# A change to a kernel

A Trainium2 kernel in raw Bass. Each change is traced through the code before it is run; then its result is given, and at the end why.

## The inputs

From the reference program:

~~~python
kernel_name = 'mk_vit_tower_postln_d1_tok_img1024_r4_6b3ebd'
~~~

The reference program's inputs, by name, type and shape:

~~~text
x: float32 [16, 3, 96, 96]
L0_tok_W_lin: float32 [256, 768]
L0_tok_b_lin: float32 [256]
L0_tok_class_token: float32 [1, 1, 256]
L0_tok_position_embeddings: float32 [1, 37, 256]
L0_attn_Wq: float32 [256, 1024]
L0_attn_Wk: float32 [256, 1024]
L0_attn_Wv: float32 [256, 512]
L0_attn_Wa: float32 [256, 8]
L0_attn_Wb: float32 [256, 8]
L0_attn_Wg: float32 [256, 512]
L0_attn_Wo: float32 [512, 256]
L0_attn_A_log: float32 [8]
L0_attn_dt_bias: float32 [8]
L0_attn_conv_q: float32 [1024, 4]
L0_attn_conv_k: float32 [1024, 4]
L0_attn_conv_v: float32 [512, 4]
L0_attn_o_norm_w: float32 [64]
L0_ffn_weight_q: int8 [256, 256]
L0_ffn_weight_scale: float32 [256]
L0_ffn_bias: float32 [256]
~~~

## The kernel

This version passes the check below. Parts that the changes do not touch are left out, as marked.

~~~python
from contextlib import ExitStack
import numpy as np
import concourse.bass as bass
from concourse import mybir
F32 = mybir.dt.float32
BF16 = mybir.dt.bfloat16
I8 = mybir.dt.int8
I32 = mybir.dt.int32
ALU = mybir.AluOpType
ACT = mybir.ActivationFunctionType
AX = mybir.AxisListType
P = 128
NSEQ, T, TP = 16, 37, 40
NT = NSEQ * TP
SPT = 3
TT = SPT * TP
NTILE = -(-NSEQ // SPT)
NTP = NTILE * TT
D = 256
DC = D // P
NF = 6
NPATCH = T - 1
H, KD, VD = 8, 128, 64
NPAIR = H // 2
KS = 4
BL = 10
NB = TP // BL
HSEQ = NSEQ // 2
HTOK = HSEQ * T
HALF = SPT * TT
EPS_NORM2 = 1e-12
EPS_RMS = 1e-5
EPS_LN = 1e-5
EPS_Q = 1e-6
MAGIC = 12582912.0
NR = (BL - 1) * (BL - 1)
TRI = 2 * BL
C_ID = 0
C_IDB = C_ID + P
C_ME = C_IDB + NT
C_MD = C_ME + NT
C_BO = C_MD + NT
C_LOC = C_BO + TT
C_TI = C_LOC + BL
C_END = C_TI + 2 * NTILE * BL
PART = 32
KPART = 2 * PART + H
LN_STEPS = 2 * SPT + 1
Q_STEPS = SPT + 2
def tiles_of(half):
    return [(n, min(TT, NT - n * TT), (n - half * SPT) * TT) for n in range(half * SPT, (half + 1) * SPT)]
ZEROED = 2 + 2 * 5 + 2 + 4 + 4
def first(pair):
    return isinstance(pair, int) and pair == 0
def last(pair):
    return isinstance(pair, int) and pair == NPAIR - 1
def rows_of(n):
    return min(TT, NT - n * TT)
def vit_layer(nc, xT, wlin, wq, wk, wv, wg, wab, wo, pos, vecs, taps, adt, onw, consts, sels, wffn, fvec, out):
    with ExitStack() as ctx:
        def sb(name, shape, dt=F32):
            return ctx.enter_context(nc.sbuf_tensor(name, shape, dt))
        def bank(name, dt=F32):
            return ctx.enter_context(nc.psum_tensor(name, [P, 2048 // mybir.dt.size(dt)], dt))
        def sem(name):
            return ctx.enter_context(nc.semaphore(name))
# ... lines 67 to 79 left out
        wo_sb = sb("wo_sb", [P, NPAIR, D])
# ... lines 81 to 84 left out
        hT = sb("hT", [P, DC, NTP])
# ... lines 86 to 96 left out
        parts = sb("parts", [KPART, NT], BF16)
        sel32 = sb("sel32", [KPART, H * TT])
        sel = sb("sel", [KPART, H * TT], BF16)
        XPW = KS - 1 + NT
        xp = [sb(f"xp{c}", [P, XPW]) for c in range(5)]
        conv = [sb(f"conv{c}", [P, NT]) for c in range(5)]
        kqv = [sb(n, [P, NTP]) for n in ("kTa", "kTb", "qTa", "qTb", "vT")]
        kT, qT, vT = kqv[0:2], kqv[2:4], kqv[4]
        qsq = [sb(f"qsq{h}", [P, NTP]) for h in range(2)]
        gate = sb("gate", [TT, NTILE, 2 * VD])
        n2 = sb("n2", [TT, 2 * NTILE])
        n2r = sb("n2r", [TT, 2 * NTILE])
        rk2 = sb("rk2", [TT, 2 * NTILE])
        cs = sb("cs", [TT, 2 * NTILE])
        eq = sb("eq", [TT, NPAIR * 2 * NTILE])
        kn = sb("kn", [TT, 2 * NTILE])
        half_c = sb("half_c", [TT, 2 * NTILE])
        mhalf_c = sb("mhalf_c", [TT, 2 * NTILE])
        dec = [sb(f"dec{h}", [TT, NT]) for h in range(2)]
        Xf = [sb(f"Xf{h}", [TT, NT]) for h in range(2)]
        Xd = [sb(f"Xd{h}", [TT, NTP]) for h in range(2)]
        EMs = sb("EMs", [TT, 2, 2, NTP])
        EM = [EMs[:, h, :, :] for h in range(2)]
# ... lines 120 to 128 left out
        ZP = [ZPs[:, h, :, :, :] for h in range(2)]
        R = sb("R", [TT, NTILE, 2, VD])
# ... lines 131 to 137 left out
        OT = sb("OT", [P, NPAIR * NTP])
# ... lines 139 to 141 left out
        def tiles_in(flat, j=0):
            return flat[0:TT, j * NTILE * D:(j + 1) * NTILE * D].rearrange("p (n d) -> p n d", d=D)
# ... lines 144 to 163 left out
        ident = cst[:, C_ID:C_ID + P]
# ... lines 165 to 171 left out
        PA = [bank("PA0"), bank("PA1")]
        PS = [bank("PS0"), bank("PS1")]
        PR = ctx.enter_context(nc.psum_tensor("PR", [P, 2, 512], F32))
        PRF = PR[:, :, :].rearrange("p b n -> p (b n)")
        PQ = NTILE * NR
        PYV = ctx.enter_context(nc.psum_tensor("PYV", [P, 2, 512], F32))
        PY = [PYV[:, 0, :], PYV[:, 1, :]]
        def in_group(banks, n):
            i = n % SPT
            return banks[i // 2][0:TT, (i % 2) * D:(i % 2 + 1) * D]
        PX = [in_group(PA, n) if n < SPT else in_group((PR[:, 0, :], PR[:, 1, :]), n) for n in range(NTILE)]
        PF = [in_group(PY, n) for n in range(NTILE)]
        PQT = [PS[n // SPT][:, :].bitcast(BF16)[:, (n % SPT) * DC * TT:(n % SPT + 1) * DC * TT]
# ... lines 185 to 215 left out
        scores_read = sem("scores_read")
# ... lines 217 to 227 left out
        zp_copied = sem("zp_copied")
# ... lines 229 to 231 left out
        gate_silu = sem("gate_silu")
        osq_done = sem("osq_done")
        o_step = sem("o_step")
        og_made = sem("og_made")
        onrm_made = sem("onrm_made")
        ogn_made = sem("ogn_made")
        otrans_done = sem("otrans_done")
        ot_copied = sem("ot_copied")
        wo_ready = sem("wo_ready")
# ... lines 241 to 261 left out
        def _(sp):
# ... lines 263 to 267 left out
            with sp.Fori(1, NPAIR) as q:
                sp.wait_ge(proj_done, q * 10 - 10 + 4)
                sp.dma_start(wk_sb[:, :, :], wk[bass.ds(q, 1)].rearrange("a p c n -> (a p) c n")).then_inc(wk_loaded, 16)
                sp.wait_ge(proj_done, q * 10 - 10 + 8)
                sp.dma_start(wq_sb[:, :, :], wq[bass.ds(q, 1)].rearrange("a p c n -> (a p) c n")).then_inc(wq_loaded, 16)
                sp.wait_ge(proj_done, q * 10)
                sp.dma_start(wv_sb[:, :, :], wv[bass.ds(q, 1)].rearrange("a p c n -> (a p) c n")).then_inc(wv_loaded, 16)
            tiled = out[0:NT // TT * TT, :].rearrange("(n p) d -> p n d", p=TT)
            sp.wait_ge(res_made, SPT)
# ... lines 277 to 283 left out
        def _(gp):
            gp.memset(hT[:, :, :], 0.0).then_inc(zeroed, 1)
            gp.memset(OT[:, :].rearrange("p (k t) -> p k t", t=NTP)[:, :, NT:], 0.0).then_inc(zeroed, 1)
            for c in range(5):
                gp.memset(xp[c][:, :], 0.0).then_inc(zeroed, 1)
# ... lines 289 to 300 left out
            def off_diagonal(h, v):
                gp.wait_ge(scores_read, v * 8 + 2 * h + 2)
                gp.tensor_tensor(EM[h][:, 0, 0:NT], Xf[h][:, :], mask_e, ALU.mult).then_inc(et_made, 1)
            def k_norm(v):
                gp.wait_ge(blk_step, v * 6 + 3)
                gp.tensor_tensor(kn[:, :], n2[:, :], half_c[:, :], ALU.pow).then_inc(kn_made, 1)
            def o_scale(h, u):
                gp.wait_ge(o_step, u * 4 + 2 * h + 2)
                gp.tensor_tensor(onrm[h][:, :], omean[h][:, :], mhalf_c[:, 0:NTILE], ALU.pow).then_inc(onrm_made, 1)
                gp.wait_ge(onrm_made, u * 2 + h + 1)
                gp.wait_ge(og_made, u * 2 + h + 1)
                gp.tensor_tensor(ogn[:, :, h, :], og[h][:, :, :],
                                 onrm[h][:, :].unsqueeze(2).broadcast_to([TT, NTILE, VD]),
                                 ALU.mult).then_inc(ogn_made, 1)
            def body(u, v):
                if v is not None:
                    off_diagonal(0, v)
                    off_diagonal(1, v)
                    k_norm(v)
                if u is not None:
                    o_scale(0, u)
                    o_scale(1, u)
# ... lines 323 to 327 left out
            def deviation(g, norm):
                step, rs, made = ((ln1_step, rs1, rs1_made), (ln2_step, rs2, rs2_made))[norm]
                gp.wait_ge(step, (g + 1) * LN_STEPS)
                gp.tensor_tensor(rs[:, g * SPT:(g + 1) * SPT], ve[:, norm, g * SPT:(g + 1) * SPT],
                                 mhalf_c[:, 0:SPT], ALU.pow).then_inc(made, 1)
            def with_bias(n):
                gp.wait_ge(h1_made, n + 1)
                gp.tensor_tensor(h1b[:, n, :], h1[:, n, :], fv_sb[:, 1, :], ALU.add).then_inc(h1b_made, 1)
# ... lines 336 to 342 left out
        def _(act):
# ... lines 344 to 351 left out
            act.dma_start(wv_sb[:, :, :], wv[0]).then_inc(wv_loaded, 16)
            act.dma_start(wo_sb[:, :, :], wo).then_inc(tail_loaded, 16)
            act.dma_start(wf8[:, :], wffn).then_inc(tail_loaded, 16)
            act.dma_start(fv_sb[:, :, :], fvec.unsqueeze(0).broadcast_to([TT, 2, D])).then_inc(tail_loaded, 16)
            act.dma_start(onw_sb[:, :], onw).then_inc(tail_loaded, 16)
            def copy_xp(c, half, w):
                act.wait_ge(proj_done, w * 10 + 2 * c + half + 1)
                if not first(w):
                    act.wait_ge(conv_tap[c], w * 3)
                dst = xp[c][:, KS - 1:XPW].rearrange("p (n t) -> p n t", t=TP)
                act.activation(dst[:, half * HSEQ:(half + 1) * HSEQ, 0:T],
                               PA[half][:, 0:HTOK].rearrange("p (n t) -> p n t", t=T),
                               ACT.Copy).then_inc(xp_copied, 1)
            def tap0(c, w):
                act.wait_ge(xp_copied, w * 10 + 2 * c + 2)
                if not first(w):
                    act.wait_ge(silu_done[c], w)
                act.activation(conv[c][:, 0:NT], xp[c][:, 0:NT], ACT.Copy,
                               scale=tap_sb[:, bass.ds(w * (5 * KS) + c * KS, 1)]).then_inc(conv0_made[c], 1)
            def silu(c, w):
                act.wait_ge(conv_tap[c], w * 3 + 3)
                if not first(w):
                    if c < 4:
                        act.wait_ge(scores_done, w * 8 - 2 + 2 * (c % 2))
                    else:
                        act.wait_ge(vtrans_done, w * 2)
                act.activation(kqv[c][:, 0:NT], conv[c][:, 0:NT], ACT.Silu).then_inc(silu_done[c], 1)
            def square_q(h, v):
                act.wait_ge(silu_done[2 + h], v + 1)
                if not first(v):
                    act.wait_ge(qnorm_done, v)
                act.activation(qsq[h][:, 0:NT], qT[h][:, 0:NT], ACT.Square).then_inc(sq_done, 1)
            def gate_half(half, u):
                act.wait_ge(gate_done, u * 2 + half + 1)
                if last(u):
                    act.wait_ge(og_made, u * 2)
                act.activation(gate[:, half * SPT:(half + 1) * SPT, :],
                               PA[half][0:TT, 0:SPT * 2 * VD].rearrange("p (n v) -> p n v", v=2 * VD),
                               ACT.Silu).then_inc(gate_silu, 1)
            def copy_zp(h, j, u):
                act.wait_ge(zp_done, u * 6 + 3 * h + j + 1)
                act.activation(ZP[h][:, 2 * j:2 * j + 2, :, :].rearrange("p n m t -> p (n m t)"),
                               PS[(3 * h + j) % 2][0:TT, 0:4 * TT], ACT.Copy).then_inc(zp_copied, 1)
            def square_o(h, u):
                act.wait_ge(solve_done, u * 8 + 6 + h + 1)
                act.activation(osq[h][:, :, :].rearrange("p n v -> p (n v)"), PY[h][0:TT, 0:NTILE * VD],
                               ACT.Square).then_inc(osq_done, 1)
            def copy_ot(half, u):
                act.wait_ge(otrans_done, u * 2 + half + 1)
                n = HALF if half == 0 else NT - HALF
                act.activation(OT[:, bass.ds(u * NTP + half * HALF, n)], (PS if last(u) else PA)[half][:, 0:n],
                               ACT.Copy).then_inc(ot_copied, 1)
            act.wait_ge(small_loaded, 16 * 5)
            act.activation(expA[:, :], adt_sb[:, 0:1], ACT.Exp).then_inc(alpha_act, 1)
            act.wait_ge(zeroed, ZEROED)
            copy_xp(0, 0, 0)
            copy_xp(0, 1, 0)
            tap0(0, 0)
            act.wait_ge(alphaz_done, 2)
            for j in range(2):
# ... lines 412 to 435 left out
            def body(u, v, w):
                U, V, W = u is not None, v is not None, w is not None
                if W: copy_xp(0, 0, w)
                if U: copy_zp(0, 0, u)
                if U: copy_zp(0, 1, u)
                if W: copy_xp(0, 1, w)
                if U: copy_zp(0, 2, u)
                if U: copy_zp(1, 0, u)
                if V: silu(2, v)
                if U: copy_zp(1, 1, u)
                if U: copy_zp(1, 2, u)
                if U and not W: gate_half(0, u)
                if U and not W: gate_half(1, u)
                if V: square_q(0, v)
                if W: tap0(0, w)
                if V: silu(3, v)
                if W: copy_xp(1, 0, w)
                if V: square_q(1, v)
                if W: copy_xp(1, 1, w)
                if V: silu(4, v)
                if W: tap0(1, w)
                if W: copy_xp(2, 0, w)
                if W: copy_xp(2, 1, w)
                if W: tap0(2, w)
                if U: square_o(0, u)
                if U: square_o(1, u)
                if U and W: gate_half(0, u)
                if U and W: gate_half(1, u)
                if W: silu(0, w)
                if W: copy_xp(3, 0, w)
                if W: copy_xp(3, 1, w)
                if W: tap0(3, w)
                if W: silu(1, w)
                if W: copy_xp(4, 0, w)
                if W: copy_xp(4, 1, w)
                if U and not W: gate_half(0, v)
                if U and not W: gate_half(1, v)
                if U: copy_ot(0, u)
                if U: copy_ot(1, u)
                if W: tap0(4, w)
            body(None, 0, 1)
            with act.Fori(0, NPAIR - 2) as p:
                body(p, p + 1, p + 2)
            body(NPAIR - 2, NPAIR - 1, None)
            for h in range(2):
                for j in range(3):
# ... lines 482 to 485 left out
            copy_ot(1, NPAIR - 1)
            def norm1(n):
                act.wait_ge(nm1_made, n // SPT + 1)
                act.activation(h1[:, n, :], PX[n], ACT.Identity, bias=nm1[:, n:n + 1],
                               scale=rs1[:, n:n + 1]).then_inc(h1_made, 1)
            def rounded(n):
                act.wait_ge(q_step, (n // SPT + 1) * Q_STEPS)
                act.activation(hr[:, n, :], h1[:, n, :], ACT.Copy, bias=MAGIC, scale=rqs[:, n:n + 1]).then_inc(hr_made, 1)
            def integers(n):
                act.wait_ge(hr_made, n + 1)
                act.activation(hq[:, n, :], hr[:, n, :], ACT.Copy, bias=-MAGIC).then_inc(hq_made, 1)
            def norm2(n):
                act.wait_ge(nmr_made, n // SPT + 1)
                act.activation(res[:, n, :], x2[:, n, :], ACT.Identity, bias=nmr[:, n:n + 1],
                               scale=rs2[:, n:n + 1]).then_inc(res_made, 1)
            for n in range(SPT):
                norm1(n)
            for g in range(2):
                t = g * SPT
                rounded(t)
                rounded(t + 1)
                integers(t)
                rounded(t + 2)
                integers(t + 1)
                integers(t + 2)
                if g == 0:
                    for n in range(SPT, NTILE):
                        norm1(n)
            for n in range(NTILE):
                norm2(n)
        @block.vector
        def _(dve):
            dve.wait_ge(small_loaded, 16 * 5)
            for m in range(DC):
                dve.tensor_scalar(posb[:, m, :], pos_sb[:, m, 1:T], vec_sb[:, 0, m:m + 1], None, ALU.add).then_inc(h_step, 1)
            dve.tensor_tensor(clsp[:, :], vec_sb[:, 1, :], pos_sb[:, :, 0], ALU.add).then_inc(h_step, 1)
            dve.wait_ge(zeroed, ZEROED)
            dve.wait_ge(h_step, 3)
            hv = hT[:, :, 0:NT].rearrange("p c (n t) -> p c n t", t=TP)
            for m in range(DC):
                dve.tensor_copy(hv[:, m, :, 0], clsp[:, m:m + 1].broadcast_to([P, NSEQ])).then_inc(h_step, 1)
# ... lines 527 to 535 left out
            def tap(c, j, w):
                if j == 1:
                    dve.wait_ge(conv0_made[c], w + 1)
                else:
                    dve.wait_ge(conv_tap[c], w * 3 + j - 1)
                dve.scalar_tensor_tensor(conv[c][:, 0:NT], xp[c][:, j:j + NT],
                                         tap_sb[:, bass.ds(w * (5 * KS) + c * KS + j, 1)],
                                         conv[c][:, 0:NT], ALU.mult, ALU.add).then_inc(conv_tap[c], 1)
            def taps(c, w):
                for j in range(1, KS):
                    tap(c, j, w)
            dve.wait_ge(alpha_act, 1)
            dve.tensor_scalar(negA[:, :], expA[:, :], -1.0, None, ALU.mult).then_inc(alpha_dve, 1)
            dve.wait_ge(alpha_act, 3)
            for j in range(2):
# ... lines 551 to 556 left out
            dve.wait_ge(beta_dve, 2)
            dve.tensor_scalar(beta[:, :, :].rearrange("p n h -> p (n h)"), rbeta[:, :], 2.0, None, ALU.mult).then_inc(beta_dve, 1)
            taps(0, 0)
            dve.wait_ge(alpha_act, 5)
# ... lines 561 to 577 left out
            def scan(h, v):
                dve.wait_ge(spread_a_done, v * 2 + h + 1)
                if not first(v):
                    dve.wait_ge(scores_read, v * 8)
                dve.tensor_tensor_scan(dec[h][:, :], PRF[0:TT, 0:NT], idb, 0.0,
                                       ALU.mult, ALU.add).then_inc(decay_scanned, 1)
            def a_half(h, half, v):
                n = HALF if half == 0 else NT - HALF
                k = 2 * h + half
                dve.wait_ge(decay_scanned, v * 2 + h + 1)
                dve.wait_ge(scores_done, v * 8 + k + 1)
                dve.tensor_tensor(Xf[h][:, half * HALF:half * HALF + n], PS[k % 2][0:TT, 0:n],
                                  dec[h][:, half * HALF:half * HALF + n], ALU.mult).then_inc(scores_read, 1)
            def own_block(h, v):
                dve.wait_ge(scores_read, v * 8 + 2 * h + 2)
                dve.tensor_tensor(Xd[h][:, 0:NT], Xf[h][:, :], mask_d, ALU.mult).then_inc(xd_made, 1)
            def gather(h, v):
                dve.wait_ge(xd_made, v * 2 + h + 1)
                dve.tensor_reduce(xg[:, h, :, :], Xd[h][:, :].rearrange("p (n b m) -> p n m b", b=SPT * NB, m=BL),
                                  AX.X, ALU.add).then_inc(xg_made, 1)
            def m_half(h, half, v):
                n = HALF if half == 0 else NT - HALF
                k = 4 + 2 * h + half
                dve.wait_ge(scores_done, v * 8 + k + 1)
                dve.tensor_tensor(EM[h][:, 1, half * HALF:half * HALF + n], PS[k % 2][0:TT, 0:n],
                                  dec[h][:, half * HALF:half * HALF + n], ALU.mult).then_inc(scores_read, 1)
            def block_scales(v):
                b = v * 6
                dve.wait_ge(xg_made, v * 2 + 2)
                dve.tensor_tensor(xgd[:, :, :], xg[:, :, :, :].rearrange("p h n m -> p (h n) m"),
                                  place.unsqueeze(1).broadcast_to([TT, 2 * NTILE, BL]), ALU.mult).then_inc(blk_step, 1)
                dve.wait_ge(blk_step, b + 1)
                dve.tensor_reduce(n2r[:, :], xgd[:, :, :], AX.X, ALU.add).then_inc(blk_step, 1)
# ... lines 611 to 615 left out
                dve.tensor_tensor(cs[:, :].rearrange("p (h n) -> p h n", h=2), rk2[:, :].rearrange("p (h n) -> p h n", h=2),
                                  beta[:, :, bass.ds(v * 2, 2)].rearrange("p n h -> p h n"), ALU.mult).then_inc(blk_step, 1)
                dve.wait_ge(blk_step, b + 5)
                dve.tensor_tensor(xgc[:, :, :, :].rearrange("p h n m -> p (h n) m"),
                                  xg[:, :, :, :].rearrange("p h n m -> p (h n) m"),
                                  cs[:, :].unsqueeze(2).broadcast_to([TT, 2 * NTILE, BL]), ALU.mult).then_inc(blk_step, 1)
            def q_norm(v):
                dve.wait_ge(qnorm_done, v + 1)
                dve.tensor_scalar(eq[:, bass.ds(v * (2 * NTILE), 2 * NTILE)], PR[0:TT, 1, PQ:PQ + 2 * NTILE],
                                  EPS_NORM2, EPS_RMS, ALU.max, ALU.mult).then_inc(eq_made, 1)
            def spread(h, v):
                dve.wait_ge(blk_step, v * 6 + 6)
                dve.tensor_tensor(spr[h][:, :].rearrange("p (n m u) -> p n m u", m=BL - 1, u=BL - 1),
                                  xgc[:, h, :, 1:BL].unsqueeze(3).broadcast_to([TT, NTILE, BL - 1, BL - 1]),
                                  place[:, 0:BL - 1].unsqueeze(1).unsqueeze(1).broadcast_to([TT, NTILE, BL - 1, BL - 1]),
                                  ALU.mult).then_inc(spread_made, 1)
            def sub_start(v):
                if not first(v):
                    dve.wait_ge(t0_made, v * 2)
                dve.tensor_copy(tri[:, :, :, :].rearrange("p h n u -> p (h n u)"), tri_init).then_inc(tri_step, 1)
            def sub_product(m, v):
                entries = PR[0:TT, :, 0:NTILE * NR].rearrange("p h (n m u) -> p h n m u", m=BL - 1, u=BL - 1)[:, :, :, m - 1, 0:m]
                dve.wait_ge(rep_done, v * 2 + 2)
                dve.wait_ge(tri_step, v * TRI + 2 * (BL - m) - 1)
                dve.tensor_tensor(tmp[:, :, :, 0:m], entries, tri[:, :, :, m:m + 1].broadcast_to([TT, 2, NTILE, m]),
                                  ALU.mult).then_inc(tri_step, 1)
            def sub_difference(m, v):
                dve.wait_ge(tri_step, v * TRI + 2 * (BL - m))
                dve.tensor_tensor(tri[:, :, :, 0:m], tri[:, :, :, 0:m], tmp[:, :, :, 0:m], ALU.subtract).then_inc(tri_step, 1)
            def sub_end(v):
                dve.wait_ge(tri_step, v * TRI + TRI - 1)
                dve.tensor_tensor(tric[:, :, :, :].rearrange("p h n u -> p (h n) u"),
                                  tri[:, :, :, :].rearrange("p h n u -> p (h n) u"),
                                  cs[:, :].unsqueeze(2).broadcast_to([TT, 2 * NTILE, BL]), ALU.mult).then_inc(tri_step, 1)
            def expand(h, v):
                if h == 0:
                    dve.wait_ge(tri_step, v * TRI + TRI)
                dve.tensor_tensor(T0[h][:, :].rearrange("p (n b u) -> p n b u", b=SPT * NB, u=BL),
                                  tric[:, h, :, :].unsqueeze(2).broadcast_to([TT, NTILE, SPT * NB, BL]),
                                  block_ones.rearrange("p (b u) -> p b u", u=BL).unsqueeze(1).broadcast_to(
                                      [TT, NTILE, SPT * NB, BL]), ALU.mult).then_inc(t0_made, 1)
            def rhs(half, v):
                if half == 0:
                    dve.wait_ge(kn_made, v + 1)
                    if not first(v):
                        dve.wait_ge(y_made, v * 6)
                dve.wait_ge(vtrans_done, v * 2 + half + 1)
                for h in range(2):
                    src = PA[half][0:TT, 0:SPT * 2 * VD].rearrange("p (n h v) -> p n h v", h=2, v=VD)[:, :, h, :]
                    dve.tensor_tensor(R[:, half * SPT:(half + 1) * SPT, h, :], src,
                                      kn[:, h * NTILE + half * SPT:h * NTILE + (half + 1) * SPT].unsqueeze(2)
                                      .broadcast_to([TT, SPT, VD]), ALU.mult).then_inc(r_made, 1)
            def y_round(h, j, u):
                dve.wait_ge(solve_done, u * 8 + 2 * j + h + 1)
                dve.tensor_tensor(y[h][:, :, :], R[:, :, h, :],
                                  PY[h][0:TT, 0:NTILE * VD].rearrange("p (n v) -> p n v", v=VD),
                                  ALU.subtract).then_inc(y_made, 1)
            def o_gate(h, u):
                dve.wait_ge(osq_done, u * 2 + h + 1)
                dve.wait_ge(gate_silu, u * 2 + 2)
                dve.tensor_tensor(og[h][:, :, :], PY[h][0:TT, 0:NTILE * VD].rearrange("p (n v) -> p n v", v=VD),
                                  gate[:, :, h * VD:(h + 1) * VD], ALU.mult).then_inc(og_made, 1)
            def o_norm(h, u):
                dve.wait_ge(osq_done, u * 2 + h + 1)
                dve.tensor_reduce(osum[h][:, :], osq[h][:, :, :], AX.X, ALU.add).then_inc(o_step, 1)
                dve.wait_ge(o_step, u * 4 + 2 * h + 1)
                dve.scalar_tensor_tensor(omean[h][:, :], osum[h][:, :], 1.0 / VD,
                                         eq[:, bass.ds(u * (2 * NTILE) + h * NTILE, NTILE)],
                                         ALU.mult, ALU.add).then_inc(o_step, 1)
            dve.wait_ge(cst_loaded, 16)
            def body(u, v, w):
                U, V, W = u is not None, v is not None, w is not None
                if V: scan(0, v)
                if V: tap(3, 1, v)
                if V: scan(1, v)
                if V: tap(4, 1, v)
                if V: tap(3, 2, v)
                if V: tap(4, 2, v)
                if V: tap(3, 3, v)
                if U: y_round(0, 0, u)
                if V: tap(4, 3, v)
                if V: a_half(0, 0, v)
                if V: a_half(0, 1, v)
                if U: y_round(1, 0, u)
                if V: own_block(0, v)
                if V: a_half(1, 0, v)
                if V: a_half(1, 1, v)
                if U: y_round(0, 1, u)
                if V: gather(0, v)
                if V: own_block(1, v)
                if U: y_round(1, 1, u)
                if V: m_half(0, 0, v)
                if V: m_half(0, 1, v)
                if V: gather(1, v)
                if U: y_round(0, 2, u)
                if V: block_scales(v)
                if U: y_round(1, 2, u)
                if V: m_half(1, 0, v)
                if V: spread(0, v)
                if V: q_norm(v)
                if V: spread(1, v)
                if V: m_half(1, 1, v)
                if V: rhs(0, v)
                if V: rhs(1, v)
                if V: sub_start(v)
                if W: taps(0, w)
                for m in range(BL - 1, 0, -1):
                    if V: sub_product(m, v)
                    if W and m % 3 == 0: tap(1, 4 - m // 3, w)
                    if V: sub_difference(m, v)
                    if U and m == 8: o_norm(0, u)
                    if U and m == 7: o_norm(1, u)
                    if U and m == 6: o_gate(0, u)
                    if U and m == 5: o_gate(1, u)
                if V: sub_end(v)
                if W: tap(2, 1, w)
                if V: expand(0, v)
                if W: tap(2, 2, w)
                if V: expand(1, v)
                if W: tap(2, 3, w)
# ... lines 736 to 738 left out
            dve.wait_ge(tail_loaded, 16 * 4)
            dve.tensor_scalar(wo_sb[:, :, :], wo_sb[:, :, :], onw_sb[:, 0:1], None, ALU.mult).then_inc(wo_ready, 1)
            dve.tensor_copy(wf[:, :, :].rearrange("p c n -> p (c n)"), wf8[:, :].bitcast(I8)).then_inc(wo_ready, 1)
            dve.tensor_copy(idb16[:, :], ident).then_inc(wo_ready, 1)
            body(NPAIR - 2, NPAIR - 1, None)
            for j in range(NB - 1):
# ... lines 745 to 749 left out
            def group(g):
                return range(g * SPT, (g + 1) * SPT)
            def bank_full(n):
                return n + 2 if n % SPT == 0 else n + 1
            def moments(g, norm, step):
                st, mv = ((st1, mv1), (st2, mv2))[norm]
                for i, n in enumerate(group(g)):
                    dve.wait_ge(step, g * LN_STEPS + i + 1)
                    dve.bn_aggr(mv[:, n, :], st[:, n, :]).then_inc(step, 1)
                dve.wait_ge(step, g * LN_STEPS + 2 * SPT)
                dve.tensor_scalar(ve[:, norm, g * SPT:(g + 1) * SPT], mv[:, g * SPT:(g + 1) * SPT, 1],
                                  EPS_LN, None, ALU.add).then_inc(step, 1)
            def stats(g):
                for n in group(g):
                    dve.wait_ge(x1_done, bank_full(n))
                    dve.bn_stats(st1[:, n, :], PX[n]).then_inc(ln1_step, 1)
                moments(g, 0, ln1_step)
            def centre(g, mv, rs, nm, made, done):
                t = slice(g * SPT, (g + 1) * SPT)
                dve.wait_ge(made, g + 1)
                dve.scalar_tensor_tensor(nm[:, t], mv[:, t, 0], -1.0, rs[:, t], ALU.mult, ALU.mult).then_inc(done, 1)
            def q_scale(g):
                t = slice(g * SPT, (g + 1) * SPT)
                for n in group(g):
                    dve.wait_ge(h1_made, n + 1)
                    dve.tensor_reduce(amax[:, n:n + 1], h1[:, n, :], AX.X, ALU.max, apply_absolute_value=True).then_inc(q_step, 1)
                dve.wait_ge(q_step, g * Q_STEPS + SPT)
                dve.tensor_scalar(qs[:, t], amax[:, t], EPS_Q, 1.0 / 127.0, ALU.max, ALU.mult).then_inc(q_step, 1)
                dve.wait_ge(q_step, g * Q_STEPS + SPT + 1)
                dve.reciprocal(rqs[:, t], qs[:, t]).then_inc(q_step, 1)
            def clip(g):
                for n in group(g):
                    dve.wait_ge(qT_done, (g + 1) * SPT)
                    dve.tensor_scalar(hqT[:, n, :, :], PQT[n], -128.0, 127.0, ALU.max, ALU.min).then_inc(hqT_made, 1)
            def ln2(g):
                for n in group(g):
                    dve.wait_ge(ffn_done, bank_full(n))
                    dve.scalar_tensor_tensor(f2[:, n, :], PF[n], qs[:, n:n + 1], fv_sb[:, 0, :],
                                             ALU.mult, ALU.mult).then_inc(ffn_step, 1)
                for i, n in enumerate(group(g)):
                    dve.wait_ge(ffn_step, g * 2 * SPT + i + 1)
                    dve.wait_ge(h1b_made, n + 1)
                    dve.tensor_tensor(x2[:, n, :], f2[:, n, :], h1b[:, n, :], ALU.add).then_inc(ffn_step, 1)
                for i, n in enumerate(group(g)):
                    dve.wait_ge(ffn_step, g * 2 * SPT + SPT + i + 1)
                    dve.bn_stats(st2[:, n, :], x2[:, n, :]).then_inc(ln2_step, 1)
                moments(g, 1, ln2_step)
            stats(0)
            stats(1)
            centre(0, mv1, rs1, nm1, rs1_made, nm1_made)
            centre(1, mv1, rs1, nm1, rs1_made, nm1_made)
            q_scale(0)
            clip(0)
            q_scale(1)
            ln2(0)
            clip(1)
            centre(0, mv2, rs2, nmr, rs2_made, nmr_made)
            ln2(1)
            centre(1, mv2, rs2, nmr, rs2_made, nmr_made)
        @block.tensor
        def _(pe):
            for j in range(NF):
                pe.wait_ge(patch_loaded[j], 32)
                for m in range(DC):
                    for half in range(2):
                        n = HSEQ * NPATCH
                        mm = pe.matmul((PA, PS)[m][half][:, 0:n], wlin_sb[:, j, m * P:(m + 1) * P],
                                       x_sb[:, j, half * n:(half + 1) * n], start=(j == 0), stop=(j == NF - 1))
            mm.then_inc(patch_done, 1)
            w_of = ((wk_sb, 0), (wk_sb, 1), (wq_sb, 0), (wq_sb, 1), (wv_sb, 0))
            landed = (wk_loaded, wk_loaded, wq_loaded, wq_loaded, wv_loaded)
            read = [None, None]
            def take(half, sem, value):
                if read[half] is not None:
                    pe.wait_ge(*read[half])
                read[half] = (sem, value)
            def project(c, half, w):
                if half == 0:
                    pe.wait_ge(landed[c], w * 16 + 16)
                wt, h = w_of[c]
                take(half, xp_copied, w * 10 + 2 * c + half + 1)
                for k in range(DC):
                    mm = pe.matmul(PA[half][:, 0:HTOK], wt[:, k, h * KD:(h + 1) * KD],
                                   hT[:, k, 0:NT].rearrange("p (n t) -> p n t", t=TP)[:, half * HSEQ:(half + 1) * HSEQ, 0:T],
                                   start=(k == 0), stop=(k == DC - 1))
                mm.then_inc(proj_done, 1)
            def gates(half, u):
                take(half, gate_silu, u * 2 + half + 1)
                for i, (n, _, _) in enumerate(tiles_of(half)):
                    for k in range(DC):
                        mm = pe.matmul(PA[half][0:TT, i * 2 * VD:(i + 1) * 2 * VD], hT[:, k, n * TT:(n + 1) * TT],
                                       wg_sb[:, bass.ds((u * DC + k) * (2 * VD), 2 * VD)], start=(k == 0), stop=(k == DC - 1))
                mm.then_inc(gate_done, 1)
            pe.wait_ge(small_loaded, 16 * 5)
            pe.wait_ge(h_step, 9)
            project(0, 0, 0)
            project(0, 1, 0)
            for j in range(2):
                for c in range(DC):
                    mm = pe.matmul(PY[j][0:H, 0:NT // 2], wab_sb[:, c, 0:H], hT[:, c, j * NT // 2:(j + 1) * NT // 2],
                                   start=(c == 0), stop=(c == DC - 1))
                mm.then_inc(alphaz_done, 1)
            for n in range(NTILE):
                for c in range(DC):
                    mm = pe.matmul(PRF[0:TT, n * H:(n + 1) * H], hT[:, c, n * TT:(n + 1) * TT], wab_sb[:, c, H:2 * H],
                                   start=(c == 0), stop=(c == DC - 1))
            mm.then_inc(beta_done, 1)
            for c in range(1, 5):
                project(c, 0, 0)
# ... lines 859 to 863 left out
            def spread_alpha(h, v):
                if h == 0:
                    if not first(v):
                        pe.wait_ge(tri_step, v * TRI)
                else:
                    pe.wait_ge(decay_scanned, v * 2 + 1)
                for a, b in ((0, 512), (512, NT)):
                    mm = pe.matmul(PRF[0:TT, a:b], sel[:, bass.ds((v * 2 + h) * TT, TT)], parts[:, a:b], start=True, stop=True)
                mm.then_inc(spread_a_done, 1)
            def q_norm(v):
                pe.wait_ge(sq_done, v * 2 + 2)
                pe.wait_ge(decay_scanned, v * 2 + 2)
                for h in range(2):
                    for n in range(NTILE):
                        k = PQ + h * NTILE + n
                        mm = pe.matmul(PR[0:TT, 1, k:k + 1], qsq[h][:, n * TT:(n + 1) * TT], ones[:, :], start=True, stop=True)
                mm.then_inc(qnorm_done, 1)
            def v_trans(half, v):
                pe.wait_ge(silu_done[4], v + 1)
                take(half, r_made, v * 4 + 2 * half + 2)
                for i, (n, _, _) in enumerate(tiles_of(half)):
                    mm = pe.transpose(PA[half][0:TT, i * P:(i + 1) * P], vT[:, n * TT:(n + 1) * TT], ident)
                mm.then_inc(vtrans_done, 1)
            def scores(k, v, u):
                q, h, half = k // 4, (k // 2) % 2, k % 2
                if k >= 2:
                    pe.wait_ge(scores_read, v * 8 + k - 1)
                elif u is not None:
                    pe.wait_ge(zp_copied, u * 6 + 5 + k)
                if half == 0:
                    pe.wait_ge(silu_done[2 * q + h], v + 1)
                    if q:
                        pe.wait_ge(silu_done[h], v + 1)
                for n, cols, off in tiles_of(half):
                    mm = pe.matmul(PS[k % 2][0:TT, off:off + cols], kT[h][:, n * TT:(n + 1) * TT],
                                   (kT, qT)[q][h][:, n * TT:n * TT + cols], start=True, stop=True)
                mm.then_inc(scores_done, 1)
            def replicate(h, v):
                pe.wait_ge(spread_made, v * 2 + h + 1)
                if h == 1:
                    pe.wait_ge(eq_made, v + 1)
                pe.matmul(PR[0:TT, h, 0:NTILE * NR], block_ones, spr[h][:, :], start=True, stop=True).then_inc(rep_done, 1)
            def zp(h, j, u):
                i = 3 * h + j
                if j == 0:
                    pe.wait_ge(t0_made, u * 2 + h + 1)
                    pe.wait_ge(et_made, u * 2 + h + 1)
                if i < 2:
                    pe.wait_ge(scores_read, u * 8 + 8)
                else:
                    pe.wait_ge(zp_copied, u * 6 + i - 1)
                for n in (2 * j, 2 * j + 1):
                    mm = pe.matmul(PS[i % 2][0:TT, (n % 2) * 2 * TT:(n % 2 + 1) * 2 * TT], T0[h][:, n * TT:(n + 1) * TT],
                                   EM[h][:, :, n * TT:(n + 1) * TT], start=True, stop=True)
                mm.then_inc(zp_done, 1)
            def solve(h, j, u):
                if j == 0:
                    pe.wait_ge(zp_copied, u * 6 + 3 * h + 3)
                    pe.wait_ge(r_made, u * 4 + 4)
                else:
                    pe.wait_ge(y_made, u * 6 + 2 * (j - 1) + h + 1)
                for n in range(NTILE):
                    mm = pe.matmul(PY[h][0:TT, n * VD:(n + 1) * VD], ZP[h][:, n, 1 if j == NB - 1 else 0, :],
                                   y[h][:, n, :] if j else R[:, n, h, :], start=True, stop=True)
                mm.then_inc(solve_done, 1)
            def o_trans(half, u):
                pe.wait_ge(ogn_made, u * 2 + 2)
                if last(u):
                    pe.wait_ge(zp_copied, u * 6 + 6)
                else:
                    take(half, ot_copied, u * 2 + half + 1)
                for n, cols, off in tiles_of(half):
                    mm = pe.transpose((PS if last(u) else PA)[half][:, off:off + cols],
                                      ogn[0:cols, n, :, :].rearrange("p h v -> p (h v)"), cst[0:cols, C_ID:C_ID + cols])
                mm.then_inc(otrans_done, 1)
            def body(u, v, w):
                U, V, W = u is not None, v is not None, w is not None
                if V: spread_alpha(0, v)
                if W: project(0, 0, w)
                if U: zp(0, 0, u)
                if V: spread_alpha(1, v)
                if U: zp(0, 1, u)
                if W: project(0, 1, w)
                if U: zp(0, 2, u)
                if U: zp(1, 0, u)
                if U: solve(0, 0, u)
                if U: zp(1, 1, u)
                if U: zp(1, 2, u)
                if U and not W: gates(0, u)
                if U and not W: gates(1, u)
                if W: project(1, 0, w)
                if V: scores(0, v, u)
                if V: scores(1, v, u)
                if U: solve(1, 0, u)
                if V: scores(2, v, u)
                if U: solve(0, 1, u)
                if V: scores(3, v, u)
                if W: project(1, 1, w)
                if U: solve(1, 1, u)
                if V: scores(4, v, u)
                if V: scores(5, v, u)
                if W: project(2, 0, w)
                if U: solve(0, 2, u)
                if V: scores(6, v, u)
                if W: project(2, 1, w)
                if U: solve(1, 2, u)
                if V: q_norm(v)
                if V: scores(7, v, u)
                if V: v_trans(0, v)
                if V: v_trans(1, v)
                if U and not W: gates(0, v)
                if U and not W: gates(1, v)
                if U: solve(0, 3, u)
                if V: replicate(0, v)
                if V: replicate(1, v)
                if U: solve(1, 3, u)
                if U and W: gates(0, u)
                if U and W: gates(1, u)
                if W: project(3, 0, w)
                if W: project(3, 1, w)
                if W: project(4, 0, w)
                if W: project(4, 1, w)
                if U: o_trans(0, u)
                if U: o_trans(1, u)
            body(None, 0, 1)
            with pe.Fori(0, NPAIR - 2) as p:
                read[:] = [(conv0_made[4], p + 2), (conv0_made[4], p + 2)]
                body(p, p + 1, p + 2)
            read[:] = [(conv0_made[4], NPAIR), (conv0_made[4], NPAIR)]
            body(NPAIR - 2, NPAIR - 1, None)
            pe.wait_ge(wo_ready, 3)
            def attn_out(n, pairs):
                if 0 in pairs:
                    for c in range(DC):
                        pe.matmul(PX[n][:, c * P:(c + 1) * P], hT[:, c, n * TT:(n + 1) * TT], ident,
                                  start=(c == 0 and n % SPT % 2 == 0), stop=False)
                for k in pairs:
                    mm = pe.matmul(PX[n], OT[:, k * NTP + n * TT:k * NTP + (n + 1) * TT], wo_sb[:, k, :],
                                   start=False, stop=(k == NPAIR - 1 and n % SPT != 0))
                return mm
            early = range(NPAIR - 1)
            u = NPAIR - 1
            zp(0, 0, u)
            zp(0, 1, u)
            pe.wait_ge(ot_copied, 2 * u)
            attn_out(0, early)
            zp(0, 2, u)
            zp(1, 0, u)
            solve(0, 0, u)
            zp(1, 1, u)
            zp(1, 2, u)
            attn_out(1, early)
            for j in range(NB - 1):
                solve(1, j, u)
                solve(0, j + 1, u)
            solve(1, NB - 1, u)
            for n in range(2, NTILE):
                attn_out(n, early)
            o_trans(0, u)
            o_trans(1, u)
            for n in range(NTILE):
                pe.wait_ge(ot_copied, 2 * u + n // SPT + 1)
                attn_out(n, (u,)).then_inc(x1_done, 1)
            def q_trans(n):
                pe.wait_ge(hq_made, n + 1)
                for c in range(DC):
                    mm = pe.transpose(PQT[n][:, c, :], hq[:, n, c * P:(c + 1) * P], idb16[0:TT, 0:TT])
                mm.then_inc(qT_done, 1)
            def ffn(n):
                pe.wait_ge(hqT_made, n + 1)
                if n >= SPT:
                    pe.wait_ge(ffn_step, SPT)
                for c in range(DC):
                    mm = pe.matmul(PF[n], hqT[:, n, c, :], wf[:, c, :], start=(c == 0), stop=(c == DC - 1))
                mm.then_inc(ffn_done, 1)
            for g in range(2):
                for n in range(g * SPT, (g + 1) * SPT):
# ... lines 1041 to 1043 left out
def constants():
# ... lines 1045 to 1049 left out
    c[0:TT, C_IDB:C_IDB + NT] = np.tile(np.eye(TT), (1, NTILE))[:, 0:NT]
    c[0:TT, C_ME:C_ME + NT] = np.tile(~own, (1, NTILE))[:, 0:NT]
    c[0:TT, C_MD:C_MD + NT] = np.tile(own, (1, NTILE))[:, 0:NT]
    c[0:TT, C_BO:C_BO + TT] = own
    c[0:TT, C_LOC:C_LOC + BL] = loc[:, None] == np.arange(BL)[None]
    c[0:TT, C_TI:C_TI + 2 * NTILE * BL] = np.tile(loc[:, None] == np.arange(BL)[None], (1, 2 * NTILE))
    return c
def selectors():
    c = np.zeros((KPART, H * TT), np.float32)
    for j in range(3):
        c[j * PART:j * PART + H] = np.repeat(np.eye(H), TT, axis=1)
    return c
def by_pair(w, width):
    return w.reshape(DC, P, NPAIR, width).transpose(2, 1, 0, 3)
def kernel(**inputs):
# ... lines 1065 to 1091 left out
    args = [nc.dram_tensor(k, v.shape, mybir.dt.from_np(v.dtype), kind="ExternalInput").ap() for k, v in arrays.items()]
    out = nc.dram_tensor("out_slots", (NT, D), F32, kind="ExternalOutput").ap()
# ... lines 1094 to 1097 left out
~~~

## The check

Each version is built for the chip and then run in the instruction-level simulator with its race detector on. The run must end, and the outputs must be finite and agree with the reference within bounds. A version can fail by a data race, a semaphore race, a deadlock, NaN or inf, wrong values, a read of memory that it has not written, or a refusal by the build. The simulator fills memory that was never written with NaN and refuses most reads of bytes that still belong to an earlier tile. The race detector takes semaphore waits and drains, with what follows from them, as order. Queue order serves between TensorE's matmuls and transposes, except in the row-tile case below; on another engine it does not order a compute instruction's write after an earlier compute instruction's read, whatever the distance. It also counts as data races, when nothing orders them, two engines on one PSUM bank and 32-partition quadrant, reads included; two matmuls from different row tiles of one tiling mode into one bank and quadrant; and two Pool instructions in which different Q7 cores both read or both write the same 16 partitions, the cores being counted from each operand's start partition. A wait on an engine's compute instruction covers its earlier compute instructions. Most reads of SBUF or PSUM bytes last written under another tensor's name are refused, padding included.

## Change 1, to the kernel above

~~~diff
--- before.py
+++ after.py
@@ -54,6 +54,8 @@
     return isinstance(pair, int) and pair == 0
 def last(pair):
     return isinstance(pair, int) and pair == NPAIR - 1
+def late(pair):
+    return isinstance(pair, int) and pair >= NPAIR - 2
 def rows_of(n):
     return min(TT, NT - n * TT)
 def vit_layer(nc, xT, wlin, wq, wk, wv, wg, wab, wo, pos, vecs, taps, adt, onw, consts, sels, wffn, fvec, out):
@@ -103,7 +105,9 @@
         kqv = [sb(n, [P, NTP]) for n in ("kTa", "kTb", "qTa", "qTb", "vT")]
         kT, qT, vT = kqv[0:2], kqv[2:4], kqv[4]
         qsq = [sb(f"qsq{h}", [P, NTP]) for h in range(2)]
-        gate = sb("gate", [TT, NTILE, 2 * VD])
+        gates_sb = [sb(f"gate{j}", [TT, NTILE, 2 * VD]) for j in range(2)]
+        def gate_of(pair):
+            return gates_sb[last(pair)]
         n2 = sb("n2", [TT, 2 * NTILE])
         n2r = sb("n2r", [TT, 2 * NTILE])
         rk2 = sb("rk2", [TT, 2 * NTILE])
@@ -383,9 +387,7 @@
                 act.activation(qsq[h][:, 0:NT], qT[h][:, 0:NT], ACT.Square).then_inc(sq_done, 1)
             def gate_half(half, u):
                 act.wait_ge(gate_done, u * 2 + half + 1)
-                if last(u):
-                    act.wait_ge(og_made, u * 2)
-                act.activation(gate[:, half * SPT:(half + 1) * SPT, :],
+                act.activation(gate_of(u)[:, half * SPT:(half + 1) * SPT, :],
                                PA[half][0:TT, 0:SPT * 2 * VD].rearrange("p (n v) -> p n v", v=2 * VD),
                                ACT.Silu).then_inc(gate_silu, 1)
             def copy_zp(h, j, u):
@@ -399,7 +401,7 @@
             def copy_ot(half, u):
                 act.wait_ge(otrans_done, u * 2 + half + 1)
                 n = HALF if half == 0 else NT - HALF
-                act.activation(OT[:, bass.ds(u * NTP + half * HALF, n)], (PS if last(u) else PA)[half][:, 0:n],
+                act.activation(OT[:, bass.ds(u * NTP + half * HALF, n)], (PS if late(u) else PA)[half][:, 0:n],
                                ACT.Copy).then_inc(ot_copied, 1)
             act.wait_ge(small_loaded, 16 * 5)
             act.activation(expA[:, :], adt_sb[:, 0:1], ACT.Exp).then_inc(alpha_act, 1)
@@ -457,6 +459,8 @@
                 if W: copy_xp(2, 0, w)
                 if W: copy_xp(2, 1, w)
                 if W: tap0(2, w)
+                if U and not W: gate_half(0, v)
+                if U and not W: gate_half(1, v)
                 if U: square_o(0, u)
                 if U: square_o(1, u)
                 if U and W: gate_half(0, u)
@@ -468,8 +472,6 @@
                 if W: silu(1, w)
                 if W: copy_xp(4, 0, w)
                 if W: copy_xp(4, 1, w)
-                if U and not W: gate_half(0, v)
-                if U and not W: gate_half(1, v)
                 if U: copy_ot(0, u)
                 if U: copy_ot(1, u)
                 if W: tap0(4, w)
@@ -498,7 +500,7 @@
                 act.wait_ge(nmr_made, n // SPT + 1)
                 act.activation(res[:, n, :], x2[:, n, :], ACT.Identity, bias=nmr[:, n:n + 1],
                                scale=rs2[:, n:n + 1]).then_inc(res_made, 1)
-            for n in range(SPT):
+            for n in range(SPT + 2):
                 norm1(n)
             for g in range(2):
                 t = g * SPT
@@ -509,8 +511,7 @@
                 integers(t + 1)
                 integers(t + 2)
                 if g == 0:
-                    for n in range(SPT, NTILE):
-                        norm1(n)
+                    norm1(SPT + 2)
             for n in range(NTILE):
                 norm2(n)
         @block.vector
@@ -674,7 +675,7 @@
                 dve.wait_ge(osq_done, u * 2 + h + 1)
                 dve.wait_ge(gate_silu, u * 2 + 2)
                 dve.tensor_tensor(og[h][:, :, :], PY[h][0:TT, 0:NTILE * VD].rearrange("p (n v) -> p n v", v=VD),
-                                  gate[:, :, h * VD:(h + 1) * VD], ALU.mult).then_inc(og_made, 1)
+                                  gate_of(u)[:, :, h * VD:(h + 1) * VD], ALU.mult).then_inc(og_made, 1)
             def o_norm(h, u):
                 dve.wait_ge(osq_done, u * 2 + h + 1)
                 dve.tensor_reduce(osum[h][:, :], osq[h][:, :, :], AX.X, ALU.add).then_inc(o_step, 1)
@@ -781,11 +782,12 @@
                 for n in group(g):
                     dve.wait_ge(qT_done, (g + 1) * SPT)
                     dve.tensor_scalar(hqT[:, n, :, :], PQT[n], -128.0, 127.0, ALU.max, ALU.min).then_inc(hqT_made, 1)
-            def ln2(g):
+            def scaled(g):
                 for n in group(g):
                     dve.wait_ge(ffn_done, bank_full(n))
                     dve.scalar_tensor_tensor(f2[:, n, :], PF[n], qs[:, n:n + 1], fv_sb[:, 0, :],
                                              ALU.mult, ALU.mult).then_inc(ffn_step, 1)
+            def ln2(g):
                 for i, n in enumerate(group(g)):
                     dve.wait_ge(ffn_step, g * 2 * SPT + i + 1)
                     dve.wait_ge(h1b_made, n + 1)
@@ -801,9 +803,11 @@
             q_scale(0)
             clip(0)
             q_scale(1)
+            scaled(0)
             ln2(0)
             clip(1)
             centre(0, mv2, rs2, nmr, rs2_made, nmr_made)
+            scaled(1)
             ln2(1)
             centre(1, mv2, rs2, nmr, rs2_made, nmr_made)
         @block.tensor
@@ -910,6 +914,8 @@
                     pe.wait_ge(et_made, u * 2 + h + 1)
                 if i < 2:
                     pe.wait_ge(scores_read, u * 8 + 8)
+                    if last(u):
+                        pe.wait_ge(ot_copied, u * 2)
                 else:
                     pe.wait_ge(zp_copied, u * 6 + i - 1)
                 for n in (2 * j, 2 * j + 1):
@@ -928,14 +934,31 @@
                 mm.then_inc(solve_done, 1)
             def o_trans(half, u):
                 pe.wait_ge(ogn_made, u * 2 + 2)
-                if last(u):
-                    pe.wait_ge(zp_copied, u * 6 + 6)
+                if late(u):
+                    if last(u):
+                        pe.wait_ge(zp_copied, u * 6 + 6)
+                    else:
+                        pe.wait_ge(scores_read, (u + 2) * 8)
                 else:
                     take(half, ot_copied, u * 2 + half + 1)
                 for n, cols, off in tiles_of(half):
-                    mm = pe.transpose((PS if last(u) else PA)[half][:, off:off + cols],
+                    mm = pe.transpose((PS if late(u) else PA)[half][:, off:off + cols],
                                       ogn[0:cols, n, :, :].rearrange("p h v -> p (h v)"), cst[0:cols, C_ID:C_ID + cols])
                 mm.then_inc(otrans_done, 1)
+            def attn_out(n, pairs):
+                if 0 in pairs:
+                    for c in range(DC):
+                        pe.matmul(PX[n][:, c * P:(c + 1) * P], hT[:, c, n * TT:(n + 1) * TT], ident,
+                                  start=(c == 0 and n % SPT % 2 == 0), stop=False)
+                for k in pairs:
+                    mm = pe.matmul(PX[n], OT[:, k * NTP + n * TT:k * NTP + (n + 1) * TT], wo_sb[:, k, :],
+                                   start=False, stop=(k == NPAIR - 1 and n % SPT != 0))
+                return mm
+            def early_out():
+                pe.wait_ge(wo_ready, 3)
+                pe.wait_ge(gate_silu, 2 * NPAIR)
+                for n in range(SPT):
+                    attn_out(n, range(NPAIR - 2))
             def body(u, v, w):
                 U, V, W = u is not None, v is not None, w is not None
                 if V: spread_alpha(0, v)
@@ -971,14 +994,15 @@
                 if V: scores(7, v, u)
                 if V: v_trans(0, v)
                 if V: v_trans(1, v)
-                if U and not W: gates(0, v)
-                if U and not W: gates(1, v)
-                if U: solve(0, 3, u)
                 if V: replicate(0, v)
                 if V: replicate(1, v)
+                if U: solve(0, 3, u)
                 if U: solve(1, 3, u)
                 if U and W: gates(0, u)
                 if U and W: gates(1, u)
+                if U and not W: gates(0, v)
+                if U and not W: gates(1, v)
+                if U and not W: early_out()
                 if W: project(3, 0, w)
                 if W: project(3, 1, w)
                 if W: project(4, 0, w)
@@ -991,34 +1015,24 @@
                 body(p, p + 1, p + 2)
             read[:] = [(conv0_made[4], NPAIR), (conv0_made[4], NPAIR)]
             body(NPAIR - 2, NPAIR - 1, None)
-            pe.wait_ge(wo_ready, 3)
-            def attn_out(n, pairs):
-                if 0 in pairs:
-                    for c in range(DC):
-                        pe.matmul(PX[n][:, c * P:(c + 1) * P], hT[:, c, n * TT:(n + 1) * TT], ident,
-                                  start=(c == 0 and n % SPT % 2 == 0), stop=False)
-                for k in pairs:
-                    mm = pe.matmul(PX[n], OT[:, k * NTP + n * TT:k * NTP + (n + 1) * TT], wo_sb[:, k, :],
-                                   start=False, stop=(k == NPAIR - 1 and n % SPT != 0))
-                return mm
-            early = range(NPAIR - 1)
             u = NPAIR - 1
             zp(0, 0, u)
             zp(0, 1, u)
             pe.wait_ge(ot_copied, 2 * u)
-            attn_out(0, early)
+            for n in range(SPT):
+                attn_out(n, (u - 1,))
             zp(0, 2, u)
             zp(1, 0, u)
             solve(0, 0, u)
             zp(1, 1, u)
             zp(1, 2, u)
-            attn_out(1, early)
+            attn_out(SPT, range(u))
             for j in range(NB - 1):
                 solve(1, j, u)
                 solve(0, j + 1, u)
             solve(1, NB - 1, u)
-            for n in range(2, NTILE):
-                attn_out(n, early)
+            for n in range(SPT + 1, NTILE):
+                attn_out(n, range(u))
             o_trans(0, u)
             o_trans(1, u)
             for n in range(NTILE):
~~~

### Trace

1. Diff in order.
   - `late(pair)` is new: true for Python ints 2 and 3 (NPAIR = 4).
   - `gate` becomes `gates_sb[0..1]`, picked by `gate_of`.
   - `gate_half` loses its `og_made` wait and writes `gate_of(u)`.
   - `copy_ot` reads PS for pairs 2 and 3.
   - ACT's `gate_half(·, v)` moves ahead of `square_o` in the last body.
   - `norm1` runs for n = 0..4 first, then 5 after group 0's integers.
   - `o_gate` reads `gate_of(u)`.
   - `ln2` is split into `scaled` and `ln2`.
   - `zp` of pair 3 gains `ot_copied >= 6`.
   - `o_trans` of pair 2 goes to PS, with `scores_read >= 32`.
   - `attn_out` moves up, and `early_out` accumulates pairs 0 and 1 into PA.
   - PE puts `replicate` before `solve(0,3)` and `gates(·,v)` after `solve(1,3)`.
   - The tail adds pair 2 to tiles 0..2, and tile 3 comes before the solve loop.

2. Gate buffers. `last` returns a bool, so `gates_sb[last(pair)]` indexes 0 or 1; a loop variable gives 0. Pairs 0, 1, 2 use gate0 and pair 3 uses gate1, in writer and reader alike. `gate_half(0,3)` and `(1,3)` write all six tiles of gate1 on TT partitions. `o_gate(h,3)` waits `gate_silu >= 8`, so the first read follows both writes. Is the dropped `og_made` wait needed? It protected pair 2's values in the shared buffer. Now `o_gate(·,2)` reads gate0, which nobody writes again. Pair 2's own write of gate0 against pair 1's read: ACT's earlier `copy_ot(·,1)` waits `otrans_done`, PE waited `ogn_made`, and Pool waited `og_made`. That chain is untouched.

3. Space. One tensor of 6·128·4 = 3072 bytes per partition is added. Several allocations are left out, so no total can be formed; the growth is small.

4. Order in `body(2, 3, None)`. PE: `v_trans(0,3)`, `v_trans(1,3)`, `replicate`, `solve(0,3,2)`, `solve(1,3,2)`, `gates(·,3)`, `early_out`, `o_trans(·,2)`. ACT: `silu(4,3)`, `gate_half(·,3)`, `square_o(·,2)`, `copy_ot(·,2)`. Could ACT block PE? `gate_half(·,3)` needs `gate_done` 7 and 8. `gates` needs `take` values `r_made` 14 and 16, from DVE `rhs(·,3)`. DVE reaches `rhs` after `y_round(1,2,2)` and `m_half(1,1,3)`, whose PE work precedes; it needs `osq_done` only at m = 8, later. `solve(·,3,2)` needs `y_made` 17 and 18, also before `rhs`. No cycle appears.

5. `replicate` ahead of `solve(0,3)`, also inside the loop. It waits `spread_made` and, for h = 1, `eq_made`. DVE issues `y_round(1,2,u)` before the spreads, and PE's `solve(1,2,u)` is before `replicate`. It writes PR, whereas the solve writes PY. `scan` reads of PR precede `spread` on DVE, and the wait on `spread_made` covers DVE's earlier instructions. The `q_norm` read of PR bank 1 is covered by `eq_made`. This closes.

6. `early_out` into PA: who still uses PA? `rhs(0,3)` and `rhs(1,3)` reads ended before `gates` by `r_made`. `gate_half` reads end at `gate_silu >= 8`, the value 2·NPAIR awaited. `o_trans(·,2)` would have used PA but now goes to PS. So from here PE alone has PA until the layer-norm reads.
   Operands: OT pairs 0 and 1 come from ACT `copy_ot` in earlier bodies, ahead of the eighth `gate_silu`, so that wait covers them. `wo_sb` is scaled by DVE before this body; `wo_ready >= 3` covers it, and DVE needs only `tail_loaded` for it.

7. Accumulation bits. PX[0] is PA0 columns 0:256, PX[1] PA0 256:512, PX[2] PA1 0:256. `start` is set at n = 0, c = 0 and n = 2, c = 0. The Trainium skill's PSUM page says that such a matmul clears the bits of the whole bank over the quadrants written; later matmuls without it overwrite clear columns and add on set ones. Tile 0 c = 1 and tile 1's columns are therefore overwritten first, then added to. Output rows are 120, so all four quadrants are the same each time. Between `early_out` and the tail, PE writes only PS, so the bits and sums survive. `attn_out(n, (2,))` has no `start`, then pair 3 completes. Each of pairs 0..3 is added once.

8. `o_trans(·,2)` into PS. The last PS users are scores 6 and 7 of pair 3, read by `m_half(1,0,3)` and `m_half(1,1,3)`, which bring `scores_read` to 32 = (2+2)·8. ACT's pair 2 `copy_zp` reads came before those scores through `zp_copied`. `copy_ot(half,2)` then reads the same PS[half], as `late(2)` is true there too. In the loop both sides see a non-int and keep PA.

9. Next PS writers: `zp(0,0,3)` hits PS[0] and `zp(0,1,3)` PS[1]. Both carry `ot_copied >= 6`, that is two copies each for pairs 0, 1, 2. So the reads are done. Does `ot_copied` 6 depend on `zp(·,3)`? It needs `ogn_made` 6, from Pool's `o_scale(·,2)`, which waits for `o_gate(·,2)` inside DVE's body, so no. The later `o_trans(·,3)` keeps `zp_copied >= 24`.

10. `attn_out(3, range(3))` before the solve loop. PX[3] is PR bank 0, columns 0:256. The last readers of PR are `sub_product(m,3)`. PE has already waited `t0_made` 7 and 8, from `expand`, after every `sub_product` on DVE. Tile 3's `start` clears bank 0; tile 4 has none and uses columns 256:512, still clear; tile 5 starts PR bank 1. Solves write PY only. OT pair 2 is in place after `ot_copied >= 6`.

11. PY for `solve(0,0,3)`: `o_gate(0,2)` is before `expand` on DVE, and `zp` waited `t0_made`. `square_o(·,2)` precedes `copy_ot(·,2)` on ACT, covered by `ot_copied`.

12. `norm1(3)` and `norm1(4)` earlier: they wait `nm1_made >= 2`. DVE issues `centre(0)` and `centre(1)` before `q_scale(0)`, so ACT stalling there cannot stall DVE. `centre(1)` needs Pool's `deviation(1, 0)`; Pool's call order is left out, but tiles 0..2 are still normalised first, and in the old code `centre(1)` also had to finish before `q_scale(0)`. Bank use: `nm1_made` 2 follows `stats(1)`, which waited `x1_done` 6, so PE and DVE have left PR. `h1_made` still counts in tile order; `norm1(5)` comes before group 1's `rounded`, and `q_scale(1)` waits 6.

13. `scaled(0); ln2(0)` and `scaled(1); ln2(1)` are adjacent, so DVE's order and `ffn_step` counts are unchanged. This is a pure regrouping.

14. Weighing: no open cycle, uncovered buffer reuse or lost accumulator bit was found. The riskiest new access is pair 2's transposes in PS, overwritten by `zp(·,·,3)`; `pe.wait_ge(ot_copied, u * 2)` closes it, as `gate_silu` 8 closes PA. What remains is the left-out tail lines and space. The forecast is a pass.

Verdict before the run: it passes the check (chance of passing: 92 in 100).

### Result

The version passed the check.

## Why change 1 passed

A near version failed with a data race:

~~~text
PsumBankConflict: PSUM bank conflict (core 0): PE WRITE(PS0) and the earlier Activation READ(PS0) both use PSUM bank 2, partitions 0-31, and nothing orders them: the earlier instruction is Activation instruction #145 and engine PE is only synchronized with Activation instructions through #144.
Prior Instruction I-583 : ACT Activation wait:S[otrans_done]>=5 out=[dt.float32@OT_set+1440:[[2880, 128], [1, 360]]] in=[dt.float32@PS0_set:[[512, 128], [1, 360]], 0, 1, 0] func=ActivationFunctionType.Copy  update:S[ot_copied]++1
[cut]
~~~

From that version to this one:

~~~diff
--- before.py
+++ after.py
@@ -915,4 +915,6 @@
                 if i < 2:
                     pe.wait_ge(scores_read, u * 8 + 8)
+                    if last(u):
+                        pe.wait_ge(ot_copied, u * 2)
                 else:
                     pe.wait_ge(zp_copied, u * 6 + i - 1)
~~~

The riskiest place is PS between pairs 2 and 3. `late(2)` sends pair 2's transposes to PS, and `copy_ot(half, 2)` reads them there. `zp(0, 0, 3)` and `zp(0, 1, 3)` then write the same two banks.

In the version before the change, pair 2's transposes went to PA, so these `zp` writes met no such read. The tail's `pe.wait_ge(ot_copied, 2 * u)` cannot serve now, because it stands after both `zp` calls.

The near version lacks only `if last(u): pe.wait_ge(ot_copied, u * 2)`. Its message names a PE write of PS0 against Activation #145, which waits `otrans_done` 5 and writes OT at 1440 = 2·720. That is `copy_ot(0, 2)`. The PE write is likely `zp(0, 0, 3)`. PE was ordered through #144, likely `square_o(1, 2)`, by way of `ogn_made`. The other `zp` waits, `t0_made`, `et_made` and `scores_read`, say nothing about the copy.

With u = 3 the added wait asks for 6, which is two copies for each of pairs 0, 1 and 2. The rule comes from the check's text and the message: two engines on one bank and quadrant need an order. The Trainium skill's PSUM page calls this a hardware error on trn2; a chip was not run.

The trace in hindsight. The forecast was right. Step 9 decided it: it named the reuse of PS[0] and PS[1] by pair 3's `zp` and closed it with `ot_copied >= 6`. The near version's message confirms that this wait is needed.

Step 12 leaned partly on Pool's call order, which is left out, and step 3 could form no space total. The pass settles both doubts for the build and the simulator only.

To carry over. When a change moves one stage's output into PSUM banks that a later stage also writes, check that a wait that covers the reader's completion stands before the first later write; a wait placed after that write, or one on the reader engine's preceding instruction, does not cover it.
